# A change to a kernel

A Trainium2 kernel in Tile for eight cores. Each change is traced through the code before it is run; then its result is given, and at the end why.

## The inputs

From the reference program:

~~~python
kernel_name = 'mk_decoder_postln_d1_seqx_r4_d88e9d'
~~~

The reference program's inputs, by name, type and shape, before any split over the cores:

~~~text
x: bfloat16 [4, 512, 256]
ctx_1024: bfloat16 [4, 64, 256]
L0_attn_wq: bfloat16 [256, 256]
L0_attn_wk: bfloat16 [256, 256]
L0_attn_wv: bfloat16 [256, 256]
L0_attn_wo: bfloat16 [256, 256]
L0_xattn_wq: bfloat16 [256, 256]
L0_xattn_bq: bfloat16 [256]
L0_xattn_wk: bfloat16 [256, 256]
L0_xattn_bk: bfloat16 [256]
L0_xattn_wv: bfloat16 [256, 256]
L0_xattn_bv: bfloat16 [256]
L0_xattn_wo: bfloat16 [256, 256]
L0_xattn_bo: bfloat16 [256]
L0_ffn_router_w: bfloat16 [256, 8]
L0_ffn_router_b: bfloat16 [8]
L0_ffn_w1: bfloat16 [8, 256, 256]
L0_ffn_b1: bfloat16 [8, 256]
L0_ffn_w2: bfloat16 [8, 256, 256]
L0_ffn_b2: bfloat16 [8, 256]
~~~

## The kernel

This version passes the check below.

~~~python
import ml_dtypes
import numpy as np
import concourse.bass as bass
import concourse.tile as tile
from concourse import mybir
F32 = mybir.dt.float32
BF16 = mybir.dt.bfloat16
ALU = mybir.AluOpType
AF = mybir.ActivationFunctionType
AX = mybir.AxisListType
PSUM = bass.MemoryType.PSUM
NEG = -30000.0
PICKED = -1.0e30
def input_shard_spec():
    return {
        "x": (("core_a", "core_b"), None, None),
        "ctx_1024": (("core_a", "core_b"), None, None),
        "L0_attn_wq": ("hbm", None),
        "L0_attn_wk": ("hbm", None),
        "L0_attn_wv": ("hbm", None),
    }
C_ID, C_CT, C_M1, C_M2, C_TRI, C_IOTA, C_RA, C_MB, C_MC, C_SB, C_SC, C_TROW = (
    0, 128, 256, 384, 512, 640, 768, 774, 779, 797, 809, 817)
C_I64 = 817 + 512
C_N = C_I64 + 128
def _constants():
    k = np.arange(128)[:, None]
    q = np.arange(128)[None, :]
    cb = np.zeros((128, C_N), np.float32)
    cb[:, C_ID:C_ID + 128] = k == q
    cb[:, C_CT:C_CT + 128] = np.where(k > q, NEG, 0.0)
    lt = (k < q).astype(np.float32)
    cb[:, C_M1:C_M1 + 128] = np.where(k == q, -1024.0, 1.0 - lt)
    cb[:, C_M2:C_M2 + 128] = np.where(k == q, -2048.0, 2 * lt)
    cb[:, C_TRI:C_TRI + 128] = lt
    cb[:, C_IOTA:C_IOTA + 128] = q + 1
    cb[:, C_RA:C_RA + 6] = [1, -1, 0, 2, 1, 0]
    for j in range(4):
        r = 32 * j + 16
        cb[r, C_MB] = 4
        cb[r + 1, C_MB] = 512
        cb[r + 2, C_MB + 1 + j] = 4
        for g in range(2):
            cb[r, C_MC + 9 * g] = 4
            cb[r + 1, C_MC + 9 * g] = 512
            cb[r + 2, C_MC + 9 * g + 1 + 4 * g + j] = 4
    cb[:12, C_SB:C_SB + 12] = lt[:12, :12]
    cb[:8, C_SC:C_SC + 8] = lt[:8, :8]
    cb[:, C_TROW:C_TROW + 512] = np.repeat(np.arange(4), 128)
    cb[:, C_I64:C_I64 + 128] = np.where(k == q, 64.0, 0.0)
    cf = np.zeros((128, 512 + 128 + 16), np.float32)
    cf[:, :512] = np.arange(512)
    cf[:, 512:640] = np.eye(128)
    cf[:, 640:656] = np.repeat(np.arange(4) * 128, 4)
    qp = np.zeros((128, 4, 8, 32), np.float32)
    qp[:, :, :, 16] = np.arange(128)[:, None, None]
    qp[:, :, :, 17] = np.arange(4)[None, :, None]
    qp[:, :, :, 18] = 1
    return cb.astype(ml_dtypes.bfloat16), cf, qp.astype(ml_dtypes.bfloat16).reshape(128, 1024)
def kernel(tc, ins, outs):
    nc = tc.nc
    out = outs[0]
    pid = nc.partition_id()
    half = pid % 2
    batch = pid // 2
    with (
        tc.tile_pool(name="const", bufs=1) as cpool,
        tc.tile_pool(name="wts", bufs=1) as wpool,
        tc.tile_pool(name="acts", bufs=1) as apool,
        tc.tile_pool(name="work", bufs=2) as work,
        tc.tile_pool(name="ab", bufs=2, space=PSUM) as psab,
        tc.tile_pool(name="ps", bufs=2, space=PSUM) as ps,
        tc.tile_pool(name="pst", bufs=1, space=PSUM) as pst,
        tc.tile_pool(name="pso", bufs=1, space=PSUM) as pso,
    ):
        cbn, cfn, qpn = _constants()
        cb = cpool.tile([128, C_N], BF16, name="cb")
        cf = cpool.tile([128, 656], F32, name="cf")
        q_pad = apool.tile([128, 4, 8, 32], BF16, name="q_pad")
        nc.scalar.dma_start(cb[:], nc.inline_tensor(cbn, name="const_bf")[:, :])
        nc.gpsimd.dma_start(q_pad[:].rearrange("p t h d -> p (t h d)"), nc.inline_tensor(qpn, name="const_qp")[:, :])
        nc.gpsimd.dma_start(cf[:], nc.inline_tensor(cfn, name="const_f")[:, :])
        ident = cb[:, C_ID:C_ID + 128]
        identf = cf[:, 512:640]
        ones = cpool.tile([128, 512], BF16, name="ones")
        nc.vector.memset(ones[:], 1.0)
        nhalf = cpool.tile([128, 2], F32, name="nhalf")
        nc.vector.memset(nhalf[:], -0.5)
        gm = cpool.tile([128, 8], F32, name="gm")
        nc.gpsimd.memset(gm[:], 1.0)
        nc.gpsimd.affine_select(gm[:], gm[:], pattern=[[-16, 8]], compare_op=ALU.is_ge, fill=0.0, base=0, channel_multiplier=1)
        nc.gpsimd.affine_select(gm[:], gm[:], pattern=[[16, 8]], compare_op=ALU.is_ge, fill=0.0, base=15, channel_multiplier=-1)
        oh8 = cpool.tile([8, 8, 128], BF16, name="oh8")
        nc.gpsimd.memset(oh8[:], 0.0)
        nc.gpsimd.affine_select(oh8[:], oh8[:], pattern=[[-1, 8], [0, 128]], compare_op=ALU.not_equal, fill=1.0, base=0, channel_multiplier=1)
        oh16 = cpool.tile([16, 16, 64], BF16, name="oh16")
        nc.gpsimd.memset(oh16[:], 0.0)
        nc.gpsimd.affine_select(oh16[:], oh16[:], pattern=[[-1, 16], [0, 64]], compare_op=ALU.not_equal, fill=1.0, base=0, channel_multiplier=1)
        isz = cpool.tile([128, 1], F32, name="isz")
        x_bf = apool.tile([128, 4, 256], BF16, name="x_bf")
        nc.sync.dma_start(x_bf[:], ins["x"][0].rearrange("(t p) c -> p t c", p=128))
        w3 = wpool.tile([128, 3, 256], BF16, name="w3")
        for i, n in enumerate(("wq", "wk", "wv")):
            nc.scalar.dma_start(w3[:, i, :], ins["L0_attn_" + n][:, :])
        x_own = apool.tile([128, 2, 256], BF16, name="x_own")
        nc.sync.dma_start(x_own[:], ins["x"][0, bass.ds(half * 256, 256), :].rearrange("(t p) c -> p t c", p=128))
        wo = wpool.tile([128, 2, 256], BF16, name="wo")
        nc.sync.dma_start(wo[:], ins["L0_attn_wo"][:].rearrange("(t p) c -> p t c", p=128))
        xw = {}
        for n in ("wq", "wk", "wv", "wo"):
            xw[n] = wpool.tile([128, 2, 256], BF16, name="x" + n)
            nc.sync.dma_start(xw[n][:], ins["L0_xattn_" + n].rearrange("(t p) c -> p t c", p=128))
        ctx_bf = apool.tile([64, 256], BF16, name="ctx_bf")
        nc.sync.dma_start(ctx_bf[:], ins["ctx_1024"][0])
        bq = wpool.tile([128, 2], BF16, name="bq")
        bk = wpool.tile([128, 2], BF16, name="bk")
        nc.gpsimd.dma_start(bq[:], ins["L0_xattn_bq"][:].rearrange("(t p) -> p t", p=128))
        nc.gpsimd.dma_start(bk[:], ins["L0_xattn_bk"][:].rearrange("(t p) -> p t", p=128))
        bv = wpool.tile([1, 256], BF16, name="bv")
        bo = wpool.tile([1, 256], BF16, name="bo")
        nc.gpsimd.dma_start(bv[:], ins["L0_xattn_bv"][:].unsqueeze(0))
        nc.gpsimd.dma_start(bo[:], ins["L0_xattn_bo"][:].unsqueeze(0))
        rw = wpool.tile([128, 2, 8], BF16, name="rw")
        nc.gpsimd.dma_start(rw[:], ins["L0_ffn_router_w"][:].rearrange("(t p) e -> p t e", p=128))
        rb = wpool.tile([1, 8], BF16, name="rb")
        nc.gpsimd.dma_start(rb[:], ins["L0_ffn_router_b"][:].unsqueeze(0))
        b1 = wpool.tile([128, 8, 2], BF16, name="b1")
        nc.gpsimd.dma_start(b1[:], ins["L0_ffn_b1"][:].rearrange("e (t p) -> p e t", p=128))
        b2 = wpool.tile([8, 256], BF16, name="b2")
        nc.gpsimd.dma_start(b2[:], ins["L0_ffn_b2"][:, :])
        w1 = wpool.tile([128, 8, 2, 256], BF16, name="w1")
        w2 = wpool.tile([128, 8, 2, 256], BF16, name="w2")
        def transpose_to(dst, srcs, p=128):
            pt = pst.tile([128, len(srcs), 128], BF16, name="pt", tag="pt")
            for i, s in enumerate(srcs):
                nc.tensor.transpose(pt[:, i, :p], s, ident[:p, :p])
            nc.any.tensor_copy(dst, pt[:, :, :p])
        xT = apool.tile([128, 2, 512], BF16, name="xT")
        w3T = wpool.tile([128, 2, 3, 128], BF16, name="w3T")
        ptx = psab.tile([128, 2, 4, 128], BF16, name="ptx", tag="ab")
        ptw = psab.tile([128, 2, 3, 128], BF16, name="ptw", tag="ab")
        for c in range(2):
            for t in range(4):
                nc.tensor.transpose(ptx[:, c, t, :], x_bf[:, t, c * 128:(c + 1) * 128], ident)
        nc.vector.tensor_copy(xT[:, 0, :], ptx[:, 0].rearrange("p t k -> p (t k)"))
        nc.scalar.activation(xT[:, 1, :], ptx[:, 1].rearrange("p t k -> p (t k)"), AF.Copy)
        for c in range(2):
            for i in range(3):
                nc.tensor.transpose(ptw[:, c, i, :], w3[:, i, c * 128:(c + 1) * 128], ident)
        nc.vector.tensor_copy(w3T[:, 0], ptw[:, 0])
        nc.scalar.activation(w3T[:, 1], ptw[:, 1], AF.Copy)
        k_pad = apool.tile([128, 4, 8, 32], BF16, name="k_pad")
        v_aug = apool.tile([128, 4, 8, 17], BF16, name="v_aug")
        qTm = apool.tile([128, 8, 512], BF16, name="qTm", tag="bigB")
        kT = apool.tile([128, 2, 512], BF16, name="kT")
        nc.gpsimd.memset(k_pad[:], 0.0)
        for g in range(4):
            nc.gpsimd.memset(qTm[:, 2 * g:2 * g + 2, :], 0.0)
        nc.gpsimd.memset(v_aug[:], 1.0)
        misc = pso.tile([128, 512], F32, name="misc")
        def keep_warm(n):
            for _ in range(n):
                nc.tensor.matmul(misc[:], ident, cb[:, C_TROW:C_TROW + 512], start=True, stop=True)
        y_all = apool.tile([128, 4, 24, 16], BF16, name="y_all")
        a_all = apool.tile([128, 4, 24, 16], F32, name="a_all")
        pqs = []
        for u in range(2):
            pq = psab.tile([128, 2, 512], F32, name="pq", tag="ab")
            for i in range(2):
                t = 2 * u + i
                for c in range(2):
                    nc.tensor.matmul(pq[:, i, :384], xT[:, c, t * 128:(t + 1) * 128], w3T[:, c].rearrange("p a b -> p (a b)"), start=(c == 0), stop=(c == 1))
            nc.scalar.activation(a_all[:, 2 * u:2 * u + 2].rearrange("p t a b -> p t (a b)"), pq[:, :, :384], AF.Abs)
            pqs.append(pq)
        for u in range(2):
            nc.scalar.activation(y_all[:, 2 * u:2 * u + 2].rearrange("p t a b -> p t (a b)"), pqs[u][:, :, :384], AF.Copy)
        def top2(t0, nt, lo, n, name):
            src = a_all[:, t0:t0 + nt, lo:lo + n, :]
            hi = src[:, :, :, 0:8], src[:, :, :, 8:16]
            v = nc.vector
            H = work.tile([128, nt, n, 8], F32, name="th" + name, bufs=1)
            L = work.tile([128, nt, n, 8], F32, name="tl" + name, bufs=1)
            v.tensor_tensor((H[:]), (hi[0]), (hi[1]), ALU.max)
            v.tensor_tensor((L[:]), (hi[0]), (hi[1]), ALU.min)
            w = 8
            while w > 1:
                w //= 2
                H2 = work.tile([128, nt, n, w], F32, name=f"th{name}{w}", bufs=1)
                L2 = work.tile([128, nt, n, w], F32, name=f"tl{name}{w}", bufs=1)
                M2 = work.tile([128, nt, n, w], F32, name=f"tm{name}{w}", bufs=1)
                v.tensor_tensor((M2[:]), (H[:, :, :, 0:w]), (H[:, :, :, w:2 * w]), ALU.min)
                v.tensor_tensor((L2[:]), (L[:, :, :, 0:w]), (L[:, :, :, w:2 * w]), ALU.max)
                v.tensor_tensor((H2[:]), (H[:, :, :, 0:w]), (H[:, :, :, w:2 * w]), ALU.max)
                v.tensor_tensor((L2[:]), (L2[:]), (M2[:]), ALU.max)
                H, L = H2, L2
            return H, L
        def wT(src, name):
            dst = wpool.tile([128, 2, 256], BF16, name=name)
            pt = pst.tile([128, 2, 2, 128], BF16, name="pt", tag="pt")
            for c in range(2):
                for t in range(2):
                    nc.tensor.transpose(pt[:, c, t, :], src[:, t, c * 128:(c + 1) * 128], ident)
            nc.any.tensor_copy(dst[:].rearrange("p c (t k) -> p c t k", t=2), pt[:])
            return dst
        xwT = {n: wT(xw[n], "xT" + n) for n in ("wq", "wk", "wv", "wo")}
        ctxT = apool.tile([128, 2, 64], BF16, name="ctxT")
        transpose_to(ctxT[:], [ctx_bf[:, c * 128:(c + 1) * 128] for c in range(2)], p=64)
        bqf = wpool.tile([128, 2], F32, name="bqf")
        bkf = wpool.tile([128, 2], F32, name="bkf")
        nc.vector.tensor_copy(bqf[:], bq[:])
        nc.vector.tensor_scalar(bkf[:], bk[:], 0.25, None, ALU.mult)
        kbd = apool.tile([128, 2, 8, 64], BF16, name="kbd")
        for d in range(2):
            pk = ps.tile([128, 512], F32, name="pk", tag="ps")
            for c in range(2):
                nc.tensor.matmul(pk[:, :64], xwT["wk"][:, c, d * 128:(d + 1) * 128], ctxT[:, c, :], start=(c == 0), stop=(c == 1))
            k2 = work.tile([128, 64], F32, name="k2")
            nc.scalar.activation(k2[:], pk[:, :64], AF.Identity, bias=bkf[:, d:d + 1], scale=0.25)
            nc.gpsimd.tensor_tensor(kbd[:, d], k2[:].unsqueeze(1).to_broadcast([128, 8, 64]), gm[:].unsqueeze(2).to_broadcast([128, 8, 64]), ALU.mult)
        vbd = apool.tile([128, 8, 2, 17], BF16, name="vbd")
        nc.gpsimd.memset(vbd[:], 0.0)
        nc.gpsimd.memset(vbd[0:64, :, 0, 16:17], 1.0)
        nc.gpsimd.memset(vbd[64:128, :, 1, 16:17], 1.0)
        pv = ps.tile([128, 512], F32, name="pv", tag="ps")
        for i in range(2):
            sl = slice(64 * i, 64 * i + 64)
            for c in range(2):
                nc.tensor.matmul(pv[sl, :256], ctxT[:, c, :], xwT["wv"][:, c, :], start=(c == 0), stop=False)
            nc.tensor.matmul(pv[sl, :256], ones[0:1, 0:64], bv[:], start=False, stop=True)
        for i in range(2):
            sl = slice(64 * i, 64 * i + 64)
            nc.vector.tensor_copy(vbd[sl, :, i, 0:16], pv[sl, :256].rearrange("p (a b d) -> p a b d", b=2, d=16)[:, :, i, :])
        woT = wT(wo, "woT")
        keep_warm(30)
        qs = apool.tile([128, 4, 8], F32, name="qs")
        km4 = apool.tile([128, 4, 8], F32, name="km4")
        for u in range(2):
            t0 = 2 * u
            H, L = top2(t0, 2, 0, 16, "qk")
            nc.vector.tensor_tensor(qs[:, t0:t0 + 2], H[:, :, 0:8, 0], L[:, :, 0:8, 0], ALU.add)
            nc.vector.tensor_copy(km4[:, t0:t0 + 2], H[:, :, 8:16, 0])
            keep = work.tile([128, 2, 16, 16], BF16, name="keep")
            nc.vector.tensor_tensor(keep[:], a_all[:, t0:t0 + 2, 0:16], L[:].to_broadcast([128, 2, 16, 16]), ALU.is_ge)
            nc.vector.tensor_tensor(k_pad[:, t0:t0 + 2, :, 0:16], y_all[:, t0:t0 + 2, 8:16], keep[:, :, 8:16], ALU.mult)
            nc.vector.tensor_tensor(q_pad[:, t0:t0 + 2, :, 0:16], y_all[:, t0:t0 + 2, 0:8], keep[:, :, 0:8], ALU.mult)
        for g in range(2):
            ptk = psab.tile([128, 4, 128], BF16, name="ptk", tag="ab")
            for t in range(4):
                nc.tensor.transpose(ptk[:, t, :], k_pad[:, t, 4 * g:4 * g + 4, :].rearrange("p a b -> p (a b)"), ident)
            ptq = ps.tile([128, 4, 128], BF16, name="ptq", tag="ps")
            for t in range(4):
                nc.tensor.transpose(ptq[:, t, :], q_pad[:, t, 4 * g:4 * g + 4, :].rearrange("p a b -> p (a b)"), ident)
            nc.vector.tensor_copy(kT[:, g, :].rearrange("p (t k) -> p t k", t=4), ptk[:])
            for j in range(4):
                sl = slice(32 * j, 32 * j + 32)
                dst, src = qTm[sl, 4 * g + j, :].rearrange("p (t k) -> p t k", t=4), ptq[sl]
                if j % 2 == 0:
                    nc.scalar.activation(dst, src, AF.Copy, scale=0.25)
                else:
                    nc.vector.tensor_scalar(dst, src, 0.25, None, ALU.mult)
        H, L = top2(0, 4, 16, 8, "v")
        keepv = work.tile([128, 4, 8, 16], BF16, name="keepv")
        nc.vector.tensor_tensor(keepv[:], a_all[:, :, 16:24], L[:].to_broadcast([128, 4, 8, 16]), ALU.is_ge)
        nc.vector.tensor_tensor(v_aug[:, :, :, 0:16], y_all[:, :, 16:24], keepv[:], ALU.mult)
        nc.vector.tensor_copy(w1[:, 0, 0, 0:1], kT[:, 0, 0:1])
        nc.vector.tensor_copy(w2[:, 0, 0, 0:1], kT[:, 1, 0:1])
        nc.sync.dma_start(w1[:], ins["L0_ffn_w1"][:].rearrange("e (t p) h -> p e t h", p=128))
        nc.sync.dma_start(w2[:], ins["L0_ffn_w2"][:].rearrange("e (t p) h -> p e t h", p=128))
        km = apool.tile([128, 8], F32, name="km")
        nc.vector.tensor_reduce(km[:], km4[:].rearrange("p t h -> p h t"), AX.X, ALU.max)
        pk8 = ps.tile([128, 512], F32, name="pk8", tag="ps")
        nc.tensor.transpose(pk8[:8, :128], km[:], identf)
        kmx = apool.tile([8, 1], F32, name="kmx")
        nc.vector.tensor_reduce(kmx[:], pk8[:8, :128], AX.X, ALU.max)
        kdiag = apool.tile([8, 8], F32, name="kdiag")
        nc.vector.tensor_scalar(kdiag[:], identf[:8, :8], kmx[:], None, ALU.mult)
        onef = cpool.tile([128, 128], F32, name="onef")
        nc.vector.memset(onef[:], 1.0)
        pkb = ps.tile([128, 512], F32, name="pkb", tag="ps")
        nc.tensor.matmul(pkb[:, :8], onef[0:8, :], kdiag[:], start=True, stop=True)
        bound = apool.tile([128, 4, 8], F32, name="bound")
        nc.vector.tensor_tensor(bound[:], qs[:], pkb[:, :8].unsqueeze(1).to_broadcast([128, 4, 8]), ALU.mult)
        ones128 = ones[:, 0:128]
        sA = [apool.tile([128, 1024], BF16, name=f"sA{i}") for i in range(4)]
        sE = [apool.tile([128, 512], BF16, name=f"sE{i}") for i in range(4)]
        for i in range(4):
            nc.gpsimd.memset(sA[i][:, 0:64], -1.0)
            nc.gpsimd.memset(sE[i][:, 0:64], -0.5)
            nc.gpsimd.memset(sA[i][0:64, 0:64], 1.0)
            nc.gpsimd.memset(sE[i][0:64, 0:64], 0.5)
        eps = cpool.tile([128, 2], F32, name="eps")
        nc.gpsimd.memset(eps[:, 0:1], -1e-30)
        m64 = cpool.tile([128, 1], F32, name="m64")
        nc.gpsimd.memset(m64[:], -64.0)
        i64 = cb[:, C_I64:C_I64 + 128]
        causal_t = cb[:, C_CT:C_CT + 128]
        o_own = apool.tile([128, 4, 128], BF16, name="o_own")
        cnt = [misc[:, 32 * g:32 * g + 32].rearrange("p (t h x) -> p t h x", t=4, h=4) for g in range(2)]
        pos = [misc[:, 64 + 68 * i:132 + 68 * i].rearrange("p (t d) -> p t d", t=4) for i in range(4)]
        hard = apool.tile([128, 2, 4, 4], BF16, name="hard")
        state = {}
        def stage1(pr):
            pc = ps.tile([128, 2, 256], F32, name="pc", tag="ps")
            eC = work.tile([128, 2, 256], BF16, name="eC")
            sC = work.tile([128, 2, 256], BF16, name="sC")
            eA = []
            for i in range(2):
                h = 2 * pr + i
                g, j = h // 4, h % 4
                pa = psab.tile([128, 1024], F32, name="pa", tag="ab")
                for c, dst in ((0, pa[:, 0:512]), (1, pa[:, 512:896]), (3, pa[:, 896:1024]), (2, pc[:, i, :])):
                    nc.tensor.matmul(dst, kT[:, g, c * 128:(c + 1) * 128], qTm[:, h, c * 128:512], start=(c < 2 or (c == 2 and i == 0)), stop=False, skip_group_check=True)
                    nc.tensor.matmul(dst[:, 0:128], ident, causal_t, start=False, stop=True, skip_group_check=True)
                e = work.tile([128, 1024], BF16, name="eA", bufs=4)
                b = 2 * (pr % 2) + i
                nc.scalar.activation(sA[b][:, 64:1024], pa[:, 64:1024], AF.Sign, bias=eps[:, 0:1])
                nc.vector.tensor_scalar(sE[b][:, 64:512], pa[:, 64:512], 0.0, 0.5, ALU.is_ge, ALU.subtract)
                nc.scalar.activation(e[:, 0:512], pa[:, 0:512], AF.Exp)
                nc.tensor.matmul(pa[:, 512:1024], i64, sA[b][:, 512:1024], start=False, stop=True, skip_group_check=True)
                nc.scalar.activation(e[:, 512:1024], pa[:, 512:1024], AF.Exp, bias=m64[:])
                eA.append(e)
            nc.scalar.activation(sC[:], pc[:], AF.Sign, bias=eps[:, 0:1])
            nc.tensor.matmul(pc[:].rearrange("p a b -> p (a b)"), i64, sC[:].rearrange("p a b -> p (a b)"), start=False, stop=True, skip_group_check=True)
            nc.scalar.activation(eC[:], pc[:], AF.Exp, bias=m64[:])
            state[pr] = (eA, eC, sC)
        def chunk(a, c_, i, b, c, t):
            if c == 0:
                return a[:, 128 * t:128 * t + 128]
            if c == 1:
                return a[:, 512 + 128 * (t - 1):512 + 128 * t]
            if c == 3:
                return a[:, 896:1024]
            return c_[:, i, 128 * (t - 2):128 * (t - 1)]
        def count(pr):
            eA, eC, sC = state[pr]
            for i in range(2):
                h = 2 * pr + i
                g, j = h // 4, h % 4
                b = 2 * (pr % 2) + i
                for t in range(4):
                    dst = cnt[g][:, t, j, :]
                    nc.tensor.matmul(dst, sA[b][:, 128 * t:128 * t + 128], cb[:, C_RA:C_RA + 2], start=True, stop=False)
                    nc.tensor.matmul(dst, sE[b][:, 128 * t:128 * t + 128], cb[:, C_RA + 2:C_RA + 4], start=False, stop=(t == 0))
                    for c in range(1, t + 1):
                        nc.tensor.matmul(dst, chunk(sA[b], sC, i, b, c, t), cb[:, C_RA + 4:C_RA + 6], start=False, stop=(c == t))
        def finish(pr):
            eA, eC, sC = state.pop(pr)
            for i in range(2):
                h = 2 * pr + i
                b = 2 * (pr % 2) + i
                pA = eA[i]
                rk = ps.tile([128, 512], F32, name="rk", tag="ps")
                nc.tensor.matmul(rk[:], cb[:, C_M1:C_M1 + 128], sA[b][:, 0:512], start=True, stop=False)
                nc.tensor.matmul(rk[:], cb[:, C_M2:C_M2 + 128], sE[b][:], start=False, stop=False)
                nc.tensor.matmul(rk[:, 128:512], ones128, sA[b][:, 512:896], start=False, stop=False)
                nc.tensor.matmul(rk[:, 384:512], ones128, sA[b][:, 896:1024], start=False, stop=False)
                nc.tensor.matmul(rk[:, 256:512], ones128, sC[:, i, :], start=False, stop=False)
                nc.tensor.matmul(rk[:], ones128, cb[:, C_TROW:C_TROW + 512], start=False, stop=True)
                nc.vector.scalar_tensor_tensor(pA[:, 0:512], rk[:], 0.0, eA[i][:, 0:512], ALU.is_le, ALU.mult)
                po = pos[h % 4]
                for t in range(4):
                    for c in range(t + 1):
                        nc.tensor.matmul(po[:, t, :], chunk(pA, eC, i, b, c, t), v_aug[:, c, h, :], start=(c == 0), stop=(c == t))
                rd = work.tile([128, 4], F32, name="rd")
                nc.vector.reciprocal(rd[:], po[:, :, 16])
                nc.vector.tensor_tensor(o_own[:, :, 16 * h:16 * h + 16], po[:, :, 0:16], rd[:].unsqueeze(2).to_broadcast([128, 4, 16]), ALU.mult)
        def flags(g):
            ct = work.tile([128, 4, 4], F32, name="ct")
            fl = work.tile([128, 4, 4], F32, name="fl")
            f2 = work.tile([128, 4, 4], F32, name="f2")
            bd = cf[:, 640:656].rearrange("p (t h) -> p t h", t=4)
            nc.vector.tensor_tensor(ct[:], cnt[g][:, :, :, 0], bd, ALU.add)
            nc.vector.tensor_tensor(fl[:], cnt[g][:, :, :, 1], ct[:], ALU.add)
            nc.vector.tensor_scalar(fl[:], fl[:], 0.0, None, ALU.is_lt)
            nc.vector.scalar_tensor_tensor(fl[:], ct[:], 0.0, fl[:], ALU.is_gt, ALU.max)
            nc.vector.tensor_scalar(f2[:], bound[:, :, 4 * g:4 * g + 4], 312.0, None, ALU.is_gt)
            nc.vector.tensor_tensor(hard[:, g], fl[:], f2[:], ALU.max)
        def search(name, H, n, heads, kcols, tri_c, groups):
            nk = kcols // 128
            pp = pst.tile([128, 512], F32, name="pp", tag="pt")
            nc.tensor.matmul(pp[:n, 0:1], H, ones[:, 0:1], start=True, stop=True)
            tot = work.tile([n, 128], BF16, name="tot" + name)
            nc.vector.tensor_copy(tot[:], pp[:n, 0:1].to_broadcast([n, 128]))
            pp2 = pst.tile([128, 512], F32, name="pp2", tag="pt")
            nc.tensor.matmul(pp2[:, :n], cb[:, C_TRI:C_TRI + 128], H, start=True, stop=False)
            nc.tensor.matmul(pp2[:, :n], tot[:], cb[:n, tri_c:tri_c + n], start=False, stop=True)
            slot = work.tile([128, n], BF16, name="slot" + name)
            nc.vector.scalar_tensor_tensor(slot[:], pp2[:, :n], 1.0, H, ALU.add, ALU.mult)
            G = work.tile([128, n, 128], BF16, name="G" + name, bufs=1)
            nc.vector.tensor_tensor(G[:], cb[:, C_IOTA:C_IOTA + 128].unsqueeze(1).to_broadcast([128, n, 128]), slot[:].unsqueeze(2).to_broadcast([128, n, 128]), ALU.is_equal)
            yield
            ng = len(groups)
            ph = pst.tile([128, 2, 128], F32, name="phq", tag="pt")
            for gi, g in enumerate(groups):
                for j in range(4):
                    cols = [(i, t) for i, (t, h) in enumerate(heads) if h == 4 * g + j]
                    for a, (i, t) in enumerate(cols):
                        nc.tensor.matmul(ph[32 * j:32 * j + 32, gi, :], q_pad[:, t, 4 * g + j, :], G[:, i, :], start=(a == 0), stop=(a == len(cols) - 1))
            qh = work.tile([128, 2, 128], BF16, name="qh" + name)
            nc.scalar.activation(qh[:, :ng], ph[:, :ng], AF.Copy, scale=0.25)
            nh = 4 * ng
            mc = C_MB if ng == 1 else C_MC
            pm_ = pst.tile([128, 512], F32, name="pmeta", tag="pt")
            for gi in range(ng):
                nc.tensor.matmul(pm_[:, :1 + nh], qh[:, gi, :], cb[:, mc + 9 * gi:mc + 9 * gi + 1 + nh], start=(gi == 0), stop=(gi == ng - 1))
            meta = work.tile([128, 9], F32, name="meta" + name)
            nc.vector.tensor_copy(meta[:, :1 + nh], pm_[:, :1 + nh])
            qb = work.tile([128, 1], F32, name="qb" + name)
            nc.vector.tensor_scalar(qb[:], meta[:, 0:1], 1e6, 5e5, ALU.mult, ALU.add)
            ramp = work.tile([128, kcols], F32, name="ramp" + name, bufs=1)
            nc.scalar.activation(ramp[:, :kcols], cf[:, :kcols], AF.Identity, bias=qb[:], scale=-1e6)
            psh = pst.tile([128, 512], F32, name="psh", tag="pt")
            for gi, g in enumerate(groups):
                nc.tensor.matmul(psh[:, :kcols], qh[:, gi, :], kT[:, g, :kcols], start=(gi == 0), stop=(gi == ng - 1))
            s = work.tile([128, kcols], F32, name="s" + name, bufs=1)
            nc.vector.tensor_tensor(s[:, :kcols], psh[:, :kcols], ramp[:, :kcols], ALU.min)
            yield
            buf = work.tile([128, kcols], F32, name="buf" + name, bufs=1)
            top = work.tile([128, 8, 8], F32, name="top" + name)
            for r in range(8):
                src = s if r == 0 else buf
                nc.vector.max(top[:, r, :], src[:, :kcols])
                nc.vector.match_replace(buf[:, :kcols], top[:, r, :], src[:, :kcols], PICKED)
                if r == 0:
                    nm = work.tile([128, 1], F32, name="nm" + name)
                    nc.vector.tensor_scalar(nm[:], top[:, 0, 0:1], -1.0, None, ALU.mult)
                    p = work.tile([128, kcols], BF16, name="p" + name, bufs=1)
                    nc.scalar.activation(p[:, :kcols], s[:, :kcols], AF.Exp, bias=nm[:])
                if r % 2 == 1:
                    yield
            den = work.tile([128, 1], F32, name="den" + name)
            pm = work.tile([128, kcols], BF16, name="pm" + name, bufs=1)
            nc.vector.scalar_tensor_tensor(pm[:, :kcols], buf[:, :kcols], PICKED * 0.5, p[:, :kcols], ALU.is_lt, ALU.mult, accum_out=den[:])
            pt = pst.tile([128, 4, 128], BF16, name="pt", tag="pt")
            for c in range(nk):
                nc.tensor.transpose(pt[:, c, :], pm[:, c * 128:(c + 1) * 128], ident)
            pmT = work.tile([128, 4, 128], BF16, name="pmT" + name, bufs=1)
            nc.scalar.activation(pmT[:, :nk], pt[:, :nk], AF.Copy)
            hs = work.tile([128, 8], F32, name="hs" + name)
            nc.vector.reciprocal(den[:], den[:])
            nc.vector.tensor_scalar(hs[:, :nh], meta[:, 1:1 + nh], den[:], None, ALU.mult)
            pv = pst.tile([128, 8, 16], F32, name="pvh", tag="pt")
            h0 = 4 * groups[0]
            for c in range(nk):
                nc.tensor.matmul(pv[:, :nh, :], pmT[:, c, :], v_aug[:, c, h0:h0 + nh, 0:16], start=(c == 0), stop=(c == nk - 1))
            oh_ = work.tile([128, 8, 16], BF16, name="oh" + name)
            nc.vector.tensor_tensor(oh_[:, :nh, :], pv[:, :nh, :], hs[:, :nh].unsqueeze(2).to_broadcast([128, nh, 16]), ALU.mult)
            sc = work.tile([128, kcols], BF16, name="sc" + name, bufs=1)
            nc.vector.tensor_scalar(sc[:, :kcols], cf[:, :kcols], meta[:, 0:1], None, ALU.is_equal)
            pad = pst.tile([128, 4, 8, 16], F32, name="pad", tag="pt")
            for t in sorted({t for t, _ in heads}):
                nc.tensor.matmul(pad[:, t, :nh, :], sc[:, 128 * t:128 * t + 128], oh_[:, :nh, :], start=True, stop=True)
            hm_ = hard[:].bitcast(mybir.dt.uint16)
            for g in groups:
                for t in sorted({t for t, _ in heads}):
                    gi = 4 * (g - groups[0])
                    nc.vector.copy_predicated(
                        o_own[:, t, 64 * g:64 * g + 64].rearrange("p (h d) -> p h d", h=4),
                        hm_[:, g, t, :].unsqueeze(2).to_broadcast([128, 4, 16]),
                        pad[:, t, gi:gi + 4, :])
            yield
        def step(*its):
            for it in its:
                next(it, None)
        hB = [[(t, 4 * g + j) for t in (1, 2, 3) for j in range(4)] for g in range(2)]
        hC = [(0, h) for h in range(8)]
        stage1(0)
        stage1(1)
        count(0)
        finish(0)
        count(1)
        finish(1)
        flags(0)
        sB0 = search("B0", hard[:, 0, 1:4, :].rearrange("p t h -> p (t h)"), 12, hB[0], 512, C_SB, (0,))
        stage1(2)
        step(sB0)
        count(2)
        step(sB0)
        finish(2)
        stage1(3)
        step(sB0, sB0)
        count(3)
        flags(1)
        sB1 = search("B1", hard[:, 1, 1:4, :].rearrange("p t h -> p (t h)"), 12, hB[1], 512, C_SB, (1,))
        hardC = apool.tile([128, 8], BF16, name="hardC")
        nc.vector.tensor_copy(hardC[:].rearrange("p (g h) -> p g h", g=2), hard[:, :, 0, :])
        sC_ = search("Cx", hardC[:], 8, hC, 128, C_SC, (0, 1))
        step(sB1, sC_, sB0, sB1, sC_)
        finish(3)
        for _ in range(8):
            step(sB0, sB1, sC_)
        oT_own = apool.tile([128, 512], BF16, name="oT_own")
        transpose_to(oT_own[:].rearrange("p (t k) -> p t k", t=4), [o_own[:, t, :] for t in range(4)])
        oT_all = apool.tile([128, 8, 512], BF16, name="oT_all", tag="bigA")
        with tc.collective(replica_groups=[list(range(8))], shared_outs=[oT_all[:]], sems=1) as cc:
            inc = cc.remote_dma_broadcast_einops(oT_all[:], oT_own[:], remote_sem=cc.sems[0], repeat="R p f -> S p R f")
            cc.wait_inc(cc.sems[0], inc, acquire=[oT_all[:]])
        oT = apool.tile([128, 2, 256], BF16, name="oT")
        nc.vector.tensor_copy(
            oT[:].unsqueeze(1).unsqueeze(3),
            oT_all[:].rearrange("p (b s) (h t) -> p b s h t", b=4, h=2)[:, bass.ds(batch, 1), :, bass.ds(half, 1), :],
        )
        def layernorm(y, dst, dst_bf=None):
            st = work.tile([128, 6], F32, name="st")
            mv = work.tile([128, 2], F32, name="mv")
            nc.vector.bn_stats(st[:], y)
            nc.vector.bn_aggr(mv[:], st[:])
            rs = work.tile([128, 1], F32, name="rs")
            nc.gpsimd.tensor_scalar(rs[:], mv[:, 1:2], 1e-5, 1.0, ALU.add, ALU.mult)
            nc.gpsimd.tensor_tensor(rs[:], rs[:], nhalf[:, 0:1], ALU.pow)
            nc.vector.tensor_scalar(dst, y, mv[:, 0:1], rs[:], ALU.subtract, ALU.mult)
        x1 = apool.tile([128, 2, 256], F32, name="x1")
        x1b = apool.tile([128, 2, 256], BF16, name="x1b")
        for t in range(2):
            pa = ps.tile([128, 512], F32, name="pa", tag="ps")
            for c in range(2):
                nc.tensor.matmul(pa[:, :256], oT[:, c, t * 128:(t + 1) * 128], woT[:, c, :], start=(c == 0), stop=(c == 1))
            y1 = work.tile([128, 256], F32, name="y1")
            nc.vector.tensor_tensor(y1[:], pa[:, :256], x_own[:, t, :], ALU.add)
            layernorm(y1[:], x1[:, t, :])
            nc.scalar.activation(x1b[:, t, :], x1[:, t, :], AF.Copy)
        x1T = apool.tile([128, 2, 256], BF16, name="x1T")
        for c in range(2):
            transpose_to(x1T[:, c, :].rearrange("p (t k) -> p t k", t=2), [x1b[:, t, c * 128:(c + 1) * 128] for t in range(2)])
        q2T = apool.tile([128, 2, 256], BF16, name="q2T")
        for d in range(2):
            pq = ps.tile([128, 512], F32, name="pq", tag="ps")
            for c in range(2):
                nc.tensor.matmul(pq[:, :256], xwT["wq"][:, c, d * 128:(d + 1) * 128], x1T[:, c, :], start=(c == 0), stop=(c == 1))
            nc.scalar.activation(q2T[:, d, :], pq[:, :256], AF.Identity, bias=bqf[:, d:d + 1])
        m2T = apool.tile([16, 256], BF16, name="m2T")
        for t in range(2):
            mx = work.tile([128, 16], F32, name="mx")
            for d in range(2):
                psr = ps.tile([128, 512], F32, name="psr", tag="ps")
                nc.tensor.matmul(psr[:], q2T[:, d, t * 128:(t + 1) * 128], kbd[:, d].rearrange("p a b -> p (a b)"), start=True, stop=True)
                nc.vector.tensor_reduce(mx[:, 8 * d:8 * d + 8], psr[:].rearrange("p (a b) -> p a b", a=8), AX.X, ALU.max)
            mb = work.tile([128, 16], BF16, name="mb")
            nc.vector.tensor_scalar(mb[:], mx[:], -1.0, None, ALU.mult)
            pt = pst.tile([128, 4, 128], BF16, name="pt", tag="pt")
            nc.tensor.transpose(pt[:16, 0, :], mb[:], ident)
            nc.vector.tensor_copy(m2T[:, t * 128:(t + 1) * 128], pt[:16, 0, :])
        p2 = apool.tile([128, 8, 256], BF16, name="p2")
        for pr in range(8):
            d = pr // 4
            psc = ps.tile([128, 512], F32, name="psc", tag="ps")
            nc.tensor.matmul(psc[:, :256], kbd[:, d, 2 * (pr % 4):2 * (pr % 4) + 2, :].rearrange("p a b -> p (a b)"), q2T[:, d, :], start=True, stop=False)
            nc.tensor.matmul(psc[:, :256], oh16[:, 2 * pr:2 * pr + 2, :].rearrange("p a b -> p (a b)"), m2T[:], start=False, stop=True)
            nc.scalar.activation(p2[:, pr, :], psc[:, :256], AF.Exp)
        o2 = apool.tile([128, 2, 256], BF16, name="o2")
        for t in range(2):
            po2 = ps.tile([128, 16, 17], F32, name="po2", tag="ps")
            for pr in range(8):
                nc.tensor.matmul(po2[:, 2 * pr:2 * pr + 2, :].rearrange("p a b -> p (a b)"), p2[:, pr, t * 128:(t + 1) * 128], vbd[:, pr].rearrange("p a b -> p (a b)"), start=True, stop=True)
            rd = work.tile([128, 16], F32, name="rd")
            nc.vector.reciprocal(rd[:], po2[:, :, 16])
            nc.vector.tensor_tensor(o2[:, t, :].rearrange("p (h d) -> p h d", h=16), po2[:, :, 0:16], rd[:].unsqueeze(2).to_broadcast([128, 16, 16]), ALU.mult)
        o2T = apool.tile([128, 2, 256], BF16, name="o2T")
        for c in range(2):
            transpose_to(o2T[:, c, :].rearrange("p (t k) -> p t k", t=2), [o2[:, t, c * 128:(c + 1) * 128] for t in range(2)])
        x2 = apool.tile([128, 2, 256], F32, name="x2")
        for t in range(2):
            pa = ps.tile([128, 512], F32, name="pa", tag="ps")
            for c in range(2):
                nc.tensor.matmul(pa[:, :256], o2T[:, c, t * 128:(t + 1) * 128], xwT["wo"][:, c, :], start=(c == 0), stop=False)
            nc.tensor.matmul(pa[:, :256], ones[0:1, 0:128], bo[:], start=False, stop=True)
            y1 = work.tile([128, 256], F32, name="y1")
            nc.vector.tensor_tensor(y1[:], pa[:, :256], x1[:, t, :], ALU.add)
            layernorm(y1[:], x2[:, t, :])
        x2Tf = apool.tile([128, 2, 256], F32, name="x2Tf")
        x2T = apool.tile([128, 2, 256], BF16, name="x2T")
        for c in range(2):
            ptf = ps.tile([128, 512], F32, name="ptf", tag="ps")
            for t in range(2):
                nc.tensor.transpose(ptf[:, t * 128:(t + 1) * 128], x2[:, t, c * 128:(c + 1) * 128], identf)
            nc.vector.tensor_copy(x2Tf[:, c, :], ptf[:, :256])
            nc.scalar.activation(x2T[:, c, :], ptf[:, :256], AF.Copy)
        rwf = wpool.tile([128, 2, 8], F32, name="rwf")
        nc.vector.tensor_copy(rwf[:], rw[:])
        rbf = wpool.tile([1, 8], F32, name="rbf")
        nc.vector.tensor_copy(rbf[:], rb[:])
        wm = apool.tile([128, 2, 8], F32, name="wm")
        psum_s = misc[0:8, 0:2]
        oh = {}
        for t in range(2):
            pl = ps.tile([128, 512], F32, name="pl", tag="ps")
            for c in range(2):
                nc.tensor.matmul(pl[:, :8], x2Tf[:, c, t * 128:(t + 1) * 128], rwf[:, c, :], start=(c == 0), stop=False)
            nc.tensor.matmul(pl[:, :8], onef[0:1, :], rbf[:], start=False, stop=True)
            lg = work.tile([128, 8], F32, name="lg")
            nc.vector.tensor_copy(lg[:], pl[:, :8])
            t8 = work.tile([128, 8], F32, name="t8")
            nc.vector.max(t8[:], lg[:])
            e2 = work.tile([128, 1], F32, name="e2")
            df = work.tile([128, 1], F32, name="df")
            nc.vector.tensor_tensor(df[:], t8[:, 1:2], t8[:, 0:1], ALU.subtract)
            nc.scalar.activation(e2[:], df[:], AF.Exp)
            g1 = work.tile([128, 1], F32, name="g1")
            nc.vector.tensor_scalar(g1[:], e2[:], 1.0, None, ALU.add)
            nc.vector.reciprocal(g1[:], g1[:])
            g2 = work.tile([128, 1], F32, name="g2")
            nc.vector.tensor_tensor(g2[:], g1[:], e2[:], ALU.mult)
            oh[t, 0] = apool.tile([128, 8], F32, name=f"oh{t}0")
            oh[t, 1] = apool.tile([128, 8], F32, name=f"oh{t}1")
            nc.vector.tensor_scalar(oh[t, 0][:], lg[:], t8[:, 0:1], g1[:], ALU.is_equal, ALU.mult)
            nc.vector.tensor_scalar(oh[t, 1][:], lg[:], t8[:, 1:2], g2[:], ALU.is_equal, ALU.mult)
            nc.vector.tensor_tensor(wm[:, t, :], oh[t, 0][:], oh[t, 1][:], ALU.add)
        for i in range(2):
            for t in range(2):
                nc.tensor.matmul(psum_s[:, i:i + 1], oh[t, i][:], onef[:, 0:1], start=(t == 0), stop=(t == 1))
        sums = apool.tile([8, 2], F32, name="sums")
        nc.vector.tensor_copy(sums[:], psum_s)
        all_sums = apool.tile([8, 8, 2], F32, name="all_sums")
        with tc.collective(replica_groups=[list(range(8))], shared_outs=[all_sums[:]], sems=1) as cc:
            inc = cc.remote_dma_broadcast_einops(all_sums[:], sums[:], remote_sem=cc.sems[0], repeat="R p f -> S p R f")
            cc.wait_inc(cc.sems[0], inc, acquire=[all_sums[:]])
        tot = apool.tile([8, 2], F32, name="tot")
        nc.vector.tensor_reduce(tot[:], all_sums[:].rearrange("p r i -> p i r"), AX.X, ALU.add)
        rank_row = nc.inline_tensor(__import__("numpy").array([[1.0] * 8] + [[0.0] * 8] * 7, dtype="float32"), name="is_rank0")
        flag = apool.tile([8, 1], F32, name="flag")
        nc.sync.dma_start(flag[:], rank_row[bass.ds(pid, 1), :].rearrange("a p -> p a"))
        nc.vector.tensor_scalar(tot[:], tot[:], flag[:], None, ALU.mult)
        nc.vector.tensor_tensor(wm[0:8, 0, 0:2], wm[0:8, 0, 0:2], tot[:], ALU.add)
        wmb = apool.tile([128, 2, 8], BF16, name="wmb")
        nc.vector.tensor_scalar(wmb[:], wm[:], 320.0, None, ALU.min)
        wmT = apool.tile([8, 256], BF16, name="wmT")
        pt = pst.tile([128, 4, 128], BF16, name="pt", tag="pt")
        for t in range(2):
            nc.tensor.transpose(pt[:8, t, :], wmb[:, t, :], ident)
        nc.vector.tensor_copy(wmT[:].rearrange("p (t k) -> p t k", t=2), pt[:8, 0:2, :])
        b1f = wpool.tile([128, 8, 2], F32, name="b1f")
        nc.vector.tensor_copy(b1f[:], b1[:])
        hm = apool.tile([128, 8, 2, 256], BF16, name="hm", tag="bigB")
        for e in range(8):
            pb = ps.tile([128, 512], F32, name="pb", tag="ps")
            nc.tensor.matmul(pb[:, :256], oh8[:, e, :], wmT[:], start=True, stop=True)
            wb = work.tile([128, 256], BF16, name="wb")
            nc.scalar.activation(wb[:], pb[:, :256], AF.Copy)
            xin = work.tile([128, 2, 256], BF16, name="xin")
            nc.vector.tensor_tensor(xin[:], x2T[:], wb[:].unsqueeze(1).to_broadcast([128, 2, 256]), ALU.mult)
            ph = ps.tile([128, 2, 256], F32, name="ph", tag="ps")
            for hc in range(2):
                for c in range(2):
                    nc.tensor.matmul(ph[:, hc, :], w1[:, e, c, hc * 128:(hc + 1) * 128], xin[:, c, :], start=(c == 0), stop=(c == 1))
            hh = work.tile([128, 2, 256], BF16, name="hh")
            for hc in range(2):
                nc.scalar.activation(hh[:, hc, :], ph[:, hc, :], AF.Gelu, bias=b1f[:, e, hc:hc + 1])
            nc.vector.tensor_tensor(hm[:, e], hh[:], wb[:].unsqueeze(1).to_broadcast([128, 2, 256]), ALU.mult)
        fin = apool.tile([128, 2, 256], BF16, name="fin")
        for t in range(2):
            pf = ps.tile([128, 512], F32, name="pf", tag="ps")
            tk = slice(t * 128, (t + 1) * 128)
            for e in range(8):
                for hc in range(2):
                    nc.tensor.matmul(pf[:, :256], hm[:, e, hc, tk], w2[:, e, hc, :], start=(e == 0 and hc == 0), stop=False)
            nc.tensor.matmul(pf[:, :256], wmT[:, tk], b2[:], start=False, stop=True)
            y1 = work.tile([128, 256], F32, name="y1")
            nc.vector.tensor_tensor(y1[:], pf[:, :256], x2[:, t, :], ALU.add)
            layernorm(y1[:], fin[:, t, :])
        every = apool.tile([128, 8, 512], BF16, name="every", tag="bigA")
        with tc.collective(replica_groups=[list(range(8))], shared_outs=[every[:]], sems=1) as cc:
            inc = cc.remote_dma_broadcast_einops(every[:], fin[:].rearrange("p t c -> p (t c)"), remote_sem=cc.sems[0], repeat="R p f -> S p R f")
            cc.wait_inc(cc.sems[0], inc, acquire=[every[:]])
        ov = out[:].rearrange("b (s t p) c -> p (b s) t c", p=128, t=2)
        ev = every[:].rearrange("p r (t c) -> p r t c", t=2)
        for i in range(4):
            eng = (nc.sync, nc.scalar)[i % 2]
            eng.dma_start(ov[:, 2 * i:2 * i + 2], ev[:, 2 * i:2 * i + 2])
~~~

## The check

Each version is built for the chip and then run in the instruction-level simulator with its race detector on. The run must end, and the outputs must be finite and agree with the reference within bounds. A version can fail by a data race, a semaphore race, a deadlock, NaN or inf, wrong values, a read of memory that it has not written, or a refusal by the build. The simulator fills memory that was never written with NaN and refuses most reads of bytes that still belong to an earlier tile. Tile gives a tile its slot at its first write; tiles of one tag take their slots in the order in which the code first writes them, while other ready work may be reordered; a deadlock over slots is found when the kernel is built.

## Change 1, to the kernel above

~~~diff
--- before.py
+++ after.py
@@ -22,7 +22,9 @@
 C_ID, C_CT, C_M1, C_M2, C_TRI, C_IOTA, C_RA, C_MB, C_MC, C_SB, C_SC, C_TROW = (
     0, 128, 256, 384, 512, 640, 768, 774, 779, 797, 809, 817)
 C_I64 = 817 + 512
-C_N = C_I64 + 128
+C_M2B = C_I64 + 128
+C_RB = C_M2B + 128
+C_N = C_RB + 2
 def _constants():
     k = np.arange(128)[:, None]
     q = np.arange(128)[None, :]
@@ -47,6 +49,8 @@
     cb[:12, C_SB:C_SB + 12] = lt[:12, :12]
     cb[:8, C_SC:C_SC + 8] = lt[:8, :8]
     cb[:, C_TROW:C_TROW + 512] = np.repeat(np.arange(4), 128)
+    cb[:, C_M2B:C_M2B + 128] = np.where(k == q, -1024.0, lt)
+    cb[:, C_RB:C_RB + 2] = [0, 1]
     cb[:, C_I64:C_I64 + 128] = np.where(k == q, 64.0, 0.0)
     cf = np.zeros((128, 512 + 128 + 16), np.float32)
     cf[:, :512] = np.arange(512)
@@ -243,7 +247,8 @@
             nc.vector.tensor_tensor(keep[:], a_all[:, t0:t0 + 2, 0:16], L[:].to_broadcast([128, 2, 16, 16]), ALU.is_ge)
             nc.vector.tensor_tensor(k_pad[:, t0:t0 + 2, :, 0:16], y_all[:, t0:t0 + 2, 8:16], keep[:, :, 8:16], ALU.mult)
             nc.vector.tensor_tensor(q_pad[:, t0:t0 + 2, :, 0:16], y_all[:, t0:t0 + 2, 0:8], keep[:, :, 0:8], ALU.mult)
-        for g in range(2):
+        keep_warm(8)
+        def transposed_qk(g):
             ptk = psab.tile([128, 4, 128], BF16, name="ptk", tag="ab")
             for t in range(4):
                 nc.tensor.transpose(ptk[:, t, :], k_pad[:, t, 4 * g:4 * g + 4, :].rearrange("p a b -> p (a b)"), ident)
@@ -258,14 +263,11 @@
                     nc.scalar.activation(dst, src, AF.Copy, scale=0.25)
                 else:
                     nc.vector.tensor_scalar(dst, src, 0.25, None, ALU.mult)
+        transposed_qk(0)
         H, L = top2(0, 4, 16, 8, "v")
         keepv = work.tile([128, 4, 8, 16], BF16, name="keepv")
         nc.vector.tensor_tensor(keepv[:], a_all[:, :, 16:24], L[:].to_broadcast([128, 4, 8, 16]), ALU.is_ge)
         nc.vector.tensor_tensor(v_aug[:, :, :, 0:16], y_all[:, :, 16:24], keepv[:], ALU.mult)
-        nc.vector.tensor_copy(w1[:, 0, 0, 0:1], kT[:, 0, 0:1])
-        nc.vector.tensor_copy(w2[:, 0, 0, 0:1], kT[:, 1, 0:1])
-        nc.sync.dma_start(w1[:], ins["L0_ffn_w1"][:].rearrange("e (t p) h -> p e t h", p=128))
-        nc.sync.dma_start(w2[:], ins["L0_ffn_w2"][:].rearrange("e (t p) h -> p e t h", p=128))
         km = apool.tile([128, 8], F32, name="km")
         nc.vector.tensor_reduce(km[:], km4[:].rearrange("p t h -> p h t"), AX.X, ALU.max)
         pk8 = ps.tile([128, 512], F32, name="pk8", tag="ps")
@@ -290,6 +292,7 @@
             nc.gpsimd.memset(sE[i][0:64, 0:64], 0.5)
         eps = cpool.tile([128, 2], F32, name="eps")
         nc.gpsimd.memset(eps[:, 0:1], -1e-30)
+        nc.gpsimd.memset(eps[:, 1:2], 1e-30)
         m64 = cpool.tile([128, 1], F32, name="m64")
         nc.gpsimd.memset(m64[:], -64.0)
         i64 = cb[:, C_I64:C_I64 + 128]
@@ -314,7 +317,12 @@
                 e = work.tile([128, 1024], BF16, name="eA", bufs=4)
                 b = 2 * (pr % 2) + i
                 nc.scalar.activation(sA[b][:, 64:1024], pa[:, 64:1024], AF.Sign, bias=eps[:, 0:1])
-                nc.vector.tensor_scalar(sE[b][:, 64:512], pa[:, 64:512], 0.0, 0.5, ALU.is_ge, ALU.subtract)
+                if pr < 2:
+                    nc.vector.tensor_scalar(sE[b][:, 64:512], pa[:, 64:512], 0.0, 0.5, ALU.is_ge, ALU.subtract)
+                else:
+                    nc.scalar.activation(sE[b][:, 64:512], pa[:, 64:512], AF.Sign, bias=eps[:, 1:2])
+                    nc.gpsimd.memset(sE[b][:, 0:64], -1.0)
+                    nc.gpsimd.memset(sE[b][0:64, 0:64], 1.0)
                 nc.scalar.activation(e[:, 0:512], pa[:, 0:512], AF.Exp)
                 nc.tensor.matmul(pa[:, 512:1024], i64, sA[b][:, 512:1024], start=False, stop=True, skip_group_check=True)
                 nc.scalar.activation(e[:, 512:1024], pa[:, 512:1024], AF.Exp, bias=m64[:])
@@ -340,7 +348,7 @@
                 for t in range(4):
                     dst = cnt[g][:, t, j, :]
                     nc.tensor.matmul(dst, sA[b][:, 128 * t:128 * t + 128], cb[:, C_RA:C_RA + 2], start=True, stop=False)
-                    nc.tensor.matmul(dst, sE[b][:, 128 * t:128 * t + 128], cb[:, C_RA + 2:C_RA + 4], start=False, stop=(t == 0))
+                    nc.tensor.matmul(dst, sE[b][:, 128 * t:128 * t + 128], cb[:, C_RA + 2:C_RA + 4] if pr < 2 else cb[:, C_RB:C_RB + 2], start=False, stop=(t == 0))
                     for c in range(1, t + 1):
                         nc.tensor.matmul(dst, chunk(sA[b], sC, i, b, c, t), cb[:, C_RA + 4:C_RA + 6], start=False, stop=(c == t))
         def finish(pr):
@@ -351,7 +359,8 @@
                 pA = eA[i]
                 rk = ps.tile([128, 512], F32, name="rk", tag="ps")
                 nc.tensor.matmul(rk[:], cb[:, C_M1:C_M1 + 128], sA[b][:, 0:512], start=True, stop=False)
-                nc.tensor.matmul(rk[:], cb[:, C_M2:C_M2 + 128], sE[b][:], start=False, stop=False)
+                m2 = C_M2 if pr < 2 else C_M2B
+                nc.tensor.matmul(rk[:], cb[:, m2:m2 + 128], sE[b][:], start=False, stop=False)
                 nc.tensor.matmul(rk[:, 128:512], ones128, sA[b][:, 512:896], start=False, stop=False)
                 nc.tensor.matmul(rk[:, 384:512], ones128, sA[b][:, 896:1024], start=False, stop=False)
                 nc.tensor.matmul(rk[:, 256:512], ones128, sC[:, i, :], start=False, stop=False)
@@ -464,21 +473,27 @@
                 next(it, None)
         hB = [[(t, 4 * g + j) for t in (1, 2, 3) for j in range(4)] for g in range(2)]
         hC = [(0, h) for h in range(8)]
+        nc.vector.tensor_copy(w1[:, 0, 0, 0:1], kT[:, 0, 0:1])
+        nc.vector.tensor_copy(w2[:, 0, 0, 0:1], kT[:, 0, 0:1])
+        nc.sync.dma_start(w1[:], ins["L0_ffn_w1"][:].rearrange("e (t p) h -> p e t h", p=128))
+        nc.sync.dma_start(w2[:], ins["L0_ffn_w2"][:].rearrange("e (t p) h -> p e t h", p=128))
         stage1(0)
+        transposed_qk(1)
         stage1(1)
         count(0)
         finish(0)
+        stage1(2)
         count(1)
-        finish(1)
         flags(0)
         sB0 = search("B0", hard[:, 0, 1:4, :].rearrange("p t h -> p (t h)"), 12, hB[0], 512, C_SB, (0,))
-        stage1(2)
+        step(sB0)
+        finish(1)
+        step(sB0)
+        stage1(3)
         step(sB0)
         count(2)
+        finish(2)
         step(sB0)
-        finish(2)
-        stage1(3)
-        step(sB0, sB0)
         count(3)
         flags(1)
         sB1 = search("B1", hard[:, 1, 1:4, :].rearrange("p t h -> p (t h)"), 12, hB[1], 512, C_SB, (1,))
~~~

### Trace

1. The hunks, in order.
 - Constants: `C_M2B` = 1457, `C_RB` = 1585, `C_N` = 1587, and two new column blocks are filled in `cb`.
 - `keep_warm(8)` adds eight matmuls into `misc`. The loop over `g` becomes `transposed_qk(g)`, and only g=0 is called at that place.
 - The placeholder copies and DMAs of `w1` and `w2` move to just before `stage1(0)`. The copy into `w2` now reads `kT[:, 0, 0:1]`.
 - `eps[:, 1:2]` is memset to 1e-30.
 - In `stage1`, for pr >= 2, `sE` is made by ScalarE Sign (±1), and its columns 0:64 are memset on GpSimd.
 - `count` takes `C_RB` and `finish` takes `C_M2B` for pr >= 2.
 - The driver order changes: `transposed_qk(1)` after `stage1(0)`, `stage1(2)` before `count(1)`, `finish(1)` after `flags(0)` and one search step, `stage1(3)` before `finish(2)`.

2. Constants. C_I64 = 1329, and 1329+128 = 1457; M2B fills 1457..1584, RB 1585..1586, and the width is 1587. The blocks do not overlap. `cb` and the inline tensor both use `C_N`, so one DMA fills all columns. `lt`, `k` and `q` exist before the new lines. The operand at column 1585 starts at byte 3170 of the row, a multiple of the bf16 element size, which is the alignment the Trainium skill's SBUF page asks for. Growth is 260 bytes per partition, which is small.

3. Does the arithmetic stay the same? The old `sE` is (pa>=0)-0.5 = ±0.5, weighted by M2 (-2048 on the diagonal, 2 above) and by RA[2:4] = [0, 2]. The products are ∓1024, ±1 and ±1. The new `sE` is ±1 with -1024, `lt` and [0, 1], giving the same products, all exact in bf16. At pa = 0 the Sign sees +1e-30 and gives +1, as `is_ge` did; `eps[:, 0:1]` uses the same magnitude for `sA`. A score strictly between -1e-30 and 0 would differ, which is negligible. The masked -30000 gives -0.5 the old way and -1 the new way, the same products once weighted.

4. Columns 0:64 of `sE`. Initially they are -0.5 with partitions 0..63 at +0.5. For pr=2, b = 0 and 1; for pr=3, b = 2 and 3, so all four buffers receive the -1/+1 memsets. The first memset covers 128 partitions and the second rewrites 0..63, on one engine, and Tile orders the overlap. The Sign writes 64:512, disjoint from these. `finish` reads `sE[b][:]` whole, and both writers are traced before it.

5. Is a scaled `sE` read by the wrong pair? `stage1(2)` overwrites `sA[0..1]` and `sE[0..1]`, whose last pr=0 readers are `count(0)` and `finish(0)`, both earlier in the code. `count(1)` and `finish(1)`, now later, read b = 2 and 3. `stage1(3)` overwrites b = 2 and 3 after `finish(1)`. `finish(2)`, after `stage1(3)`, reads b = 0 and 1. Every buffer matches its weights, with Tile's WAR waits holding the overwrites.

6. Slots in `work`. `eA` has bufs=4: pairs 0 and 1 fill it; `stage1(2)` takes the two slots freed by `finish(0)`, and `stage1(3)` those freed by `finish(1)`, both earlier. `eC` and `sC` have two slots: pair 2 needs pair 0's, last read in `finish(0)`; pair 3 needs pair 1's, last read in `finish(1)`. No slot request precedes its release in code order. `finish(1)` does not come after `stage1(3)`.

7. PSUM slots. The order on "ab" begins ptk(0), pa, pa, ptk(1), pa, pa; each is drained by copies or activations in its own block. On "ps" the order is ptq(0), pk8, pkb, pc(0), ptq(1), pc(1), rk, rk, pc(2), rk, rk, pc(3). `pc` is drained by its own Exp at the end of `stage1`; none is held across a later allocation. Every search tile of tag "pt" is read before the next yield. No cycle appears.

8. Is `kT` or `qTm` read before it is written? `stage1(0)` and `stage1(1)` use heads 0..3, so g = 0: `kT[:, 0]` and `qTm[:, 0..3]`, filled by `transposed_qk(0)` over the zero memset. Heads 4..7 begin in `stage1(2)`, after `transposed_qk(1)`. B0 multiplies `kT[:, 0]` only; B1 and Cx start later. The placeholder copies read `kT[:, 0, 0:1]`, already written, which explains the changed index. The full DMAs then overwrite `w1` and `w2`, ordered by Tile's WAW.

9. `misc`: can a start flag clear an open accumulation? The PSUM page of the Trainium skill says `first_mm` clears the bits of the whole bank in the quadrants written. `cnt` and `pos` share that bank, so interleaved groups would lose sums. Each group is emitted as a closed run of start to stop: in `count(1)`, then the po groups of `finish(1)`, then `count(2)`. TensorE accesses to one bank of one tensor are kept in queue order, so the runs stay closed. `keep_warm(8)` precedes the first count and its values are overwritten by start=True. The read in `flags(0)` falls between whole groups, and Tile serializes two engines on one bank.

10. Does `flags(0)` have all its counts? `cnt[0]` holds heads 0..3; `count(0)` and `count(1)` both precede it, and t and j cover all 16 pairs. `flags(1)` follows `count(2)` and `count(3)`.

11. Could B0's predicated copy land before `finish(1)` writes `o_own` columns 32:64? The generator yields after G, after s, four times in the r loop, and after the copy: seven in all. Calls 1 to 4 come with the driver lines, call 5 in the mixed step, calls 6 and 7 in the final loop. The copy runs at call 7, after `finish(1)` and `finish(3)`. The final loop's eight trips also exhaust B1 and Cx.

12. Operand legality. The Sign takes PSUM in, bf16 SBUF out, and an fp32 [128, 1] bias. GpSimd touches only SBUF here. `pa[:, 64:512]` lies in the first bank of `pa`, and the later i64 matmul writes the second bank, so the values Signed are raw scores. `transposed_qk` keeps its names local, and no later line relies on the old loop's `g`.

13. Forecast. The riskiest access is `finish(1)` reading `sA[2..3]`, `sE[2..3]`, `eC` and `sC` after `stage1(2)` has been issued. The index `b = 2 * (pr % 2) + i` and the placement of `stage1(3)` after `finish(1)` close it. The scale change of `sE` is matched by `C_M2B` and `C_RB` in both consumers. No fault is found, so the version should pass.

Verdict before the run: it passes the check (chance of passing: 92 in 100).

### Result

The version passed the check.

## Why change 1 passed

A near version read memory that it had not written, or went out of bounds:

~~~text
concourse.bass_interp.WorkerFailure: Worker process crashed during simulation: 1 (exit code 1), 2 (exit code 1), 3 (exit code 1), 4 (exit code 1), 5 (exit code 1), 6 (exit code 1), 7 (exit code 1), 8 (exit code 1)
Worker 1 raised RuntimeError: Attempt to read data for sbuf tensor eps_490 (id: 104) accessed memory that's uninitialized
(The other workers' errors are in this exception's `raised`, and on stderr.)
~~~

From that version to this one:

~~~diff
--- before.py
+++ after.py
@@ -293,4 +293,5 @@
         eps = cpool.tile([128, 2], F32, name="eps")
         nc.gpsimd.memset(eps[:, 0:1], -1e-30)
+        nc.gpsimd.memset(eps[:, 1:2], 1e-30)
         m64 = cpool.tile([128, 1], F32, name="m64")
         nc.gpsimd.memset(m64[:], -64.0)
~~~

The change gives ScalarE a new operand: for `pr >= 2`, `nc.scalar.activation(sE[b][:, 64:512], pa[:, 64:512], AF.Sign, bias=eps[:, 1:2])`. The tile is declared `[128, 2]`, but the passing code before the change writes only `eps[:, 0:1]`. Column 1 therefore has no writer unless the diff adds one. The added line `nc.gpsimd.memset(eps[:, 1:2], 1e-30)` fills all 128 partitions of that column, in code order before `stage1` is called, and Tile makes the read wait for it.

The near version lacks exactly that line. Its message names `eps_490` and "accessed memory that's uninitialized"; the only reader of column 1 is the new Sign, so that read is the likely instruction, which the message does not name. The rule comes from the message and the stated check: a read of unwritten bytes as an activation's bias is refused.

The rest holds because `sE` at ±1 is matched in both consumers, `C_RB` in `count` and `C_M2B` in `finish`, and the first 64 columns are reset to ∓1. The buffers indexed by `b = 2 * (pr % 2) + i` are reused only after their readers: `stage1(2)` follows `finish(0)`, and `stage1(3)` follows `finish(1)`.

The trace in hindsight. The forecast was right. Steps 3, 5 and 8 close the scale, buffer reuse and `kT` order. The near version's risk was barely treated: step 1 lists the `eps[:, 1:2]` memset and step 3 uses its value, but step 12 checks the bias only for type and shape, and no step asks who writes column 1 first; step 13 names another access as riskiest.

Step 7 is false: "The order on "ab" begins ptk(0), pa, pa, ptk(1)". The earlier tiles `ptx`, `ptw` and two `pq` come first under that tag; likewise `pk` twice and `pv` precede on "ps". They are drained earlier, so the finding stands.

The pass settles the doubts over slots at the build and over bank sharing in the simulator; the chip was not run.

To carry over. When an edit begins to read a further column of a tile that was declared wider than it was filled, find the write of that very column before the first read.
